# A change to a kernel

A Trainium2 kernel in raw Bass. Each change is traced through the code before it is run; then its result is given, and at the end why.

## The inputs

The reference program's inputs, by name, type and shape:

~~~text
x: float32 [6250, 128]
src: int32 [106250]
dst: int32 [106250]
edge_weight: float32 [106250]
L0_gnn_W1l: float32 [128, 128]
L0_gnn_b1l: float32 [128]
L0_gnn_W1r: float32 [128, 128]
L0_gnn_W2l: float32 [128, 128]
L0_gnn_b2l: float32 [128]
L0_gnn_W2r: float32 [128, 128]
L1_gnn_W_conv: float32 [128, 64]
L1_gnn_b_conv: float32 [64]
L1_gnn_W_lin: float32 [64, 128]
L1_gnn_b_lin: float32 [128]
L2_gnn_W1: float32 [128, 128]
L2_gnn_b1: float32 [128]
L2_gnn_W2: float32 [128, 128]
L2_gnn_b2: float32 [128]
L3_gnn_batch_ptr: int32 [11]
L3_gnn_W: float32 [3, 4, 128, 128]
L3_gnn_bias: float32 [3, 128]
L3_gnn_gamma: float32 [3, 128]
L3_gnn_beta: float32 [3, 128]
~~~

## The kernel

This version passes the check below. Parts that the changes do not touch are left out, as marked.

~~~python
import concourse.bass as bass
from concourse import mybir
from contextlib import ExitStack
import itertools
F32 = mybir.dt.float32
I32 = mybir.dt.int32
ALU = mybir.AluOpType
ACT = mybir.ActivationFunctionType
P = 128
N, D, E = 6250, 128, 106250
D1 = 64
TILES = -(-N // P)
# ... lines 13 to 20 left out
RING = 64
# ... lines 22 to 24 left out
GT = 7
GROUPS = TILES // GT
PAD_DST = 1 << 20
EPS = 1e-5
HOPS = 3
LAYERS = 3
# ... lines 31 to 34 left out
CHP = 36
STP = 39
MIX = 16
BIAS = 16
QS = 8
RB = 3
HOTS = 27
HB = 3
LEAD, TRAIL = 6, 8
GAP = 4
SLOTS = 6
UNIT = 4
ZQ = 2
NEAR = 40
WIDE = 680
WALK = 15
STG = 14
FH = 5
assert STP % HB == 0 and HOTS % HB == 0 and 2 * MIX + 4 == CHP and CHP + 3 == STP
KINDS = [0, 1, 2, 3, 4] + ["hop1", "hop2", "hop3"] * LAYERS
# ... lines 55 to 62 left out
class Split:
# ... lines 64 to 88 left out
    def group(self, pair):
        q = 0
        while sum(self.sparse[:q + 1]) <= 2 * pair:
# ... lines 92 to 96 left out
SPLITS = [FIRST] + [EARLY] * 4 + [LATE] * 9
CUT = 5
class Lanes:
    def __init__(self, chunk0, chunk1, laps, lo, hi):
# ... lines 101 to 103 left out
        assert self.lane % laps == 0 and NEAR < self.lap
# ... lines 105 to 109 left out
FROM = [SPLITS[max(a - 1, 0)] for a in range(STG)]
GROUP0 = [sum(p.ng for p in SPLITS[:a]) for a in range(STG + 1)]
BATCH0 = [sum(p.batches for p in SPLITS[:a]) for a in range(STG + 1)]
# ... lines 113 to 117 left out
DENSE_AT = {g: i for i, g in enumerate(DENSE)}
SPARSE_AT = {g: i for i, g in enumerate(SPARSE)}
MOST = max(p.pairs for p in SPLITS)
NS = TILES - 1
RBLOCKS = -(-((TILES + 1) // 2) // RB)
WINDOW = 40
# ... lines 124 to 133 stand in the diff
    first = slot if slot < MIX else MIX + 2 * (slot - MIX) if slot < MIX + 3 else slot + 3
    m = p.beat_of((pair * STP + first) // HB) * p.mm // p.beats
    k, m = divmod(m, 4 * TILES)
    ends = itertools.accumulate(o[3] * p.dense[k] for o in FROM[a].order)
    return k * FROM[a].ng + sum(e <= m for e in ends) - AHEAD_UNITS
def turning(beat):
    return [(a, r) for a in range(STG) if 0 <= beat - BEAT0[a] < 2 * SPLITS[a].beats
            for r in range(SPLITS[a].ng) if BEAT0[a] + SPLITS[a].turns[r] == beat]
def unit_turn(a, k, u):
    return UNIT0[a] + k * FROM[a].ng + u
def ln_turn(a, r):
# ... lines 145 to 151 stand in the diff
    return sum(SPLITS[i].ng for i in range(a) if turns_back(KINDS[i])) + r
ROWS = ["L0_gnn_b1l", "L0_gnn_b2l", "L1_gnn_b_lin", "L2_gnn_b1", "L2_gnn_b2"]
SQUARE = ["L0_gnn_W1l", "L0_gnn_W1r", "L0_gnn_W2l", "L0_gnn_W2r"]
def program(nc, A, out):
    ctx = ExitStack()
    with ctx:
        def sb(name, shape, dt=F32):
            return ctx.enter_context(nc.sbuf_tensor(name, shape, dt))
# ... lines 160 to 163 left out
        tables = [nc.dram_tensor(f"table{i}", (TILES * P, D), F32, kind="Internal").ap() for i in range(2)]
# ... lines 165 to 168 left out
        e_dst, e_src = (nc.dram_tensor(n, (EDGES,), I32, kind="Internal").ap() for n in ("e_dst", "e_src"))
        e_wgt = nc.dram_tensor("e_wgt", (EDGES,), F32, kind="Internal").ap()
        counts = nc.dram_tensor("counts", (len(EARLY.dense) * P, TILES * 512), F32, kind="Internal").ap()
        weights = nc.dram_tensor("weights", (len(LATE.dense) * P, TILES * 512), F32, kind="Internal").ap()
        x_kept = nc.dram_tensor("x_kept", (TILES, P, D), F32, kind="Internal").ap().rearrange("t p d -> p t d")
        xres = sb("xres", [P, TILES, D])
# ... lines 175 to 181 stand in the diff
        dmask = sb("dmask", [P, 2, TILES])
        ring_f = sb("ring_f", [P, CHP, D])
        tabs = ring_f[:, :, :].rearrange("p c d -> p (c d)")
        src_idx = tabs[:, 0:CG * P].bitcast(I32)
        dst_rel = tabs[:, CG * P:2 * CG * P]
# ... lines 187 to 191 left out
        first_dst = sb("first_dst", [1, 4], I32)
        bounds = sb("bounds", [1, 4])
        pad_i = sb("pad_i", [P, 66], I32)
        same = sb("same", [P, 2])
        lane_idx = [sb(f"lane_idx{i}", [P, p.lane], I32) for i, p in enumerate(LISTS)]
# ... lines 197 to 203 stand in the diff
        fits = sb("fits", [1, 5, PAIRS])
        fit = sb("fit", [1, 3])
        spare_i = sb("spare_i", [P, 3], I32)
        spare = sb("spare", [P, 2])
        off_f = sb("off_f", [P, 4, RBLOCKS])
        off_i = sb("off_i", [P, RBLOCKS], I32)
        d2sq = sb("d2sq", [P, TILES])
        room = sb("room", [P, SLOTS, UNIT * 512])
        rflat = room[:, :, :].rearrange("p s n -> p (s n)")
        ring = rflat[:, 0:RING * D].rearrange("p (r d) -> p r d", d=D)
        tb = rflat[:, RING * D:RING * D + GT * D].rearrange("p (t d) -> p t d", d=D)
        t = rflat[:, (RING + GT) * D:(RING + 2 * GT) * D].rearrange("p (t d) -> p t d", d=D)
        stage = sb("stage", [P, RING], I32)
        hot = sb("hot", [P, HOTS, P])
        zz = sb("zz", [P, 4 * GT, D])
# ... lines 219 to 229 left out
        w0 = sb("w0", [P, 4, D])
        wc = sb("wc", [P, D1])
        wlin = sb("wlin", [D1, D])
        bc = sb("bc", [D1, 1])
        w2 = sb("w2", [P, 2, D])
        w3 = sb("w3", [P, LAYERS * (HOPS + 1), D])
        rows = sb("rows", [P, len(ROWS), D])
        rows3 = sb("rows3", [P, 3, LAYERS, D])
        ident = sb("ident", [P, P])
# ... lines 239 to 241 left out
        iota = sb("iota", [P, P])
# ... lines 243 to 250 left out
        oflat = acc[:, :, :].rearrange("p t d -> p (t d)")
        step_f = oflat[:, 0:STEPS]
        step_i = oflat[:, 896:896 + STEPS].bitcast(I32)
        chunk_f = oflat[0:1, 1792:1792 + STEPS]
        chunk_i = oflat[0:1, 2688:2688 + STEPS].bitcast(I32)
        tile_f = oflat[0:1, 3584:3584 + STEPS]
# ... lines 257 to 265 left out
        lanes = [[rflat[:, at + i * p.width:at + (i + 1) * p.width] for i in range(n)]
                 for p, at, n in ((LISTS[0], 6784, 7), (LISTS[1], after0, 7))]
        assert after0 + 7 * LISTS[1].width <= SLOTS * UNIT * 512 and 7 * LISTS[2].width <= CHP * D
        lanes.append([tabs[:, i * LISTS[2].width:(i + 1) * LISTS[2].width] for i in range(7)])
        below = hot[:, 0:12, :].rearrange("p h d -> p (h d)")
        rows_at = RBLOCKS * P
        rows_d = tabs[:, 0:rows_at].rearrange("p (k e) -> p k e", e=P)
        rows_w = tabs[:, rows_at:2 * rows_at].rearrange("p (k e) -> p k e", e=P)
# ... lines 274 to 280 stand in the diff
        pO = pwide[:, 2048:3072]
        dense_bank = [pwide[:, i * 512:(i + 1) * 512] for i in range(2)]
        t_bank = [pwide[:, 1024 + i * 512:1536 + i * 512] for i in range(2)]
        o_bank = [pwide[:, 2048 + i * 512:2560 + i * 512] for i in range(2)]
        def names(text):
# ... lines 286 to 290 left out
        idx_staged, pe_step, hot_ready, acc_done = names("idx_staged pe_step hot_ready acc_done")
# ... lines 292 to 305 left out
        chunk_in = [sem(f"chunk_in{c}") for c in range(CHP)]
        unit_in = [sem(f"unit_in{i}") for i in range(SLOTS)]
        (unit_used, hot_built, batch_done, x_rdy, rows_out, z_done, f_zt_ps, f_zt_done, f_h_ps, f_h_done,
         lin_done, po_done, f_var, f_sd, xo_rdy, fin_rdy, f_chain, f_kept, f_back, f_out) = names(
            "unit_used hot_built batch_done x_rdy rows_out z_done f_zt_ps f_zt_done f_h_ps f_h_done "
            "lin_done po_done f_var f_sd xo_rdy fin_rdy f_chain f_kept f_back f_out")
# ... lines 312 to 351 left out
        def tiles_v(a):
            return tables[a % 2].rearrange("(t p) d -> p t d", p=P)
# ... lines 354 to 361 left out
        def uses_h(kind):
            return kind in (0, 1, "hop1")
        block = ctx.enter_context(nc.Block())
        @block.sync
        def _(sp):
# ... lines 367 to 373 left out
            def lane_load(to, a, p):
                whole_ = min((E - p.edge0) // p.lane, P)
                rest, n = E - p.edge0 - whole_ * p.lane, NEAR + 1
                rows_ = a[p.edge0:p.edge0 + whole_ * p.lane].rearrange("(p t) -> p t", t=p.lane)
                sp.dma_start(to[0:whole_, 0:p.lane], rows_).then_inc(lanes_in, 16)
                if whole_ == P:
                    rows_ = a[p.edge0 + p.lane:p.edge0 + (P + 1) * p.lane].rearrange("(p t) -> p t", t=p.lane)
                    sp.dma_start(to[:, p.lane:p.lane + n], rows_[:, 0:n]).then_inc(lanes_in, 16)
                    return
                sp.dma_start(to[0:whole_ - 1, p.lane:p.lane + n], rows_[1:whole_, 0:n]).then_inc(lanes_in, 16)
                last = a[E - rest:E].rearrange("(p t) -> p t", p=1)
                sp.dma_start(to[whole_ - 1:whole_, p.lane:p.lane + min(rest, n)], last[:, 0:min(rest, n)]).then_inc(lanes_in, 16)
                sp.dma_start(to[whole_:whole_ + 1, 0:rest], last).then_inc(lanes_in, 16)
# ... lines 387 to 393 left out
            for i, at in enumerate((LISTS[0].edge0, LISTS[1].edge0, (LISTS[0].edge0 // P + LISTS[0].lane) * P, LISTS[2].edge0)):
                sp.dma_start(first_dst[:, i:i + 1], d[at:at + 1].rearrange("(p e) -> p e", p=1)).then_inc(lanes_in, 16)
            for to, a, tail in ((e_dst, d, pad_i), (e_src, s, zflat.bitcast(I32)), (e_wgt, w, zflat)):
                sp.dma_start(to[0:E].rearrange("(p e) -> p e", p=50), a.rearrange("(p e) -> p e", p=50)).then_inc(e_out, 16)
                sp.dma_start(to[E:EDGES].rearrange("(p e) -> p e", p=P), tail[:, 0:66]).then_inc(e_out, 16)
# ... lines 399 to 406 left out
            def fast():
# ... lines 408 to 415 left out
                for a in range(STG):
# ... lines 417 to 420 left out
                    for k, w in enumerate(SPLITS[a].dense):
# ... lines 422 to 425 left out
                        for u in range(FROM[a].ng):
                            n = unit_turn(a, k, u)
                            first, nb = FROM[a].order[u][2], FROM[a].order[u][3]
# ... lines 429 to 432 left out
                            to = room[:, n % SLOTS, 0:nb * w * P].rearrange("p (b n) -> p b n", b=nb)
                            sp.dma_start(to, of[:, first:first + nb, 0:w * P]).then_inc(unit_in[n % SLOTS], 16)
                sp.wait_ge(f_out, (LATE.ng + (LATE.dense[-1] > 1)) * 16)
            def whole(way):
# ... lines 437 to 449 left out
                def dense(way, a, kind, layer):
                    rows_in = {0: hcur, 1: acc, 2: acc, 3: acc, "hop1": ring, "hop2": ring}.get(kind)
                    with sp.Fori(0, GROUPS) as g:
# ... lines 453 to 455 left out
                        sp.dma_start(table_v[:, bass.ds(g * GT, GT), :], from_).then_inc(table_done, 16)
# ... lines 457 to 478 left out
        def _(pool):
            pool.iota(iota_i[:, :], pattern=[[1, P]], base=0, channel_multiplier=0).then_inc(g_const, 1)
            pool.iota(ci[:, :], pattern=[[P, CG]], base=0, channel_multiplier=1).then_inc(g_const, 1)
            pool.iota(step_i, pattern=[[1, STEPS]], base=0, channel_multiplier=0).then_inc(g_const, 1)
            pool.memset(ones[:, :], 1.0).then_inc(g_const, 1)
            pool.memset(ident[:, :], 0.0).then_inc(g_const, 1)
# ... lines 485 to 487 left out
            def scatter(which, i):
# ... lines 489 to 494 left out
                at = q * p.lap + r
                pool.indirect_dma_start(
                    out=m, out_offset=bass.IndirectOffsetOnAxis(ap=lane_idx[which][:, at:at + 1], axis=0),
                    in_=lane_val[which][:, at:at + 1], in_offset=None).then_inc(scattered[q], 16)
            def fast():
# ... lines 500 to 517 left out
                for a, p in enumerate(SPLITS):
                    rows_from = A["x"] if a == 0 else tables[a % 2]
                    if a:
                        pool.wait_ge(rows_out, GROUP0[a] * 16)
# ... lines 522 to 524 left out
                    for c in range(p.pairs * CHP):
                        pair, slot = divmod(c, CHP)
                        if PAIR0[a] + pair > 0:
                            freed = (PAIR0[a] + pair - 1) * STP + last_step(slot)
                            pool.wait_ge(batch_done, freed // HB + 1)
# ... lines 530 to 550 left out
            def gather(way, a, kind, layer):
# ... lines 552 to 557 left out
                def lap(it, n):
                    for s in range(0, n, SUB):
                        pool.wait_ge(pe_step, way.step(a) + it * RING + (s + SUB - NQ))
                        if s % NQ == 0:
                            pool.wait_ge(idx_staged, a * (way.chunks // NQ) + it * (RING // NQ) + (s // NQ + 1))
# ... lines 563 to 567 left out
                laps, rest = divmod(way.chunks, RING)
# ... lines 569 to 574 left out
        def _(act):
            for i, n in enumerate(SQUARE):
# ... lines 577 to 583 left out
            for i, n in enumerate(ROWS):
                act.dma_start(rows[:, i, :], A[n].partition_broadcast(P)).then_inc(in_w, 16)
            for i, n in enumerate(("bias", "gamma", "beta")):
# ... lines 587 to 600 left out
            def post(a, r):
                kind, G, p = KINDS[a], GROUP0[a] + r, SPLITS[a]
                _, sparse_, first, w, k = p.order[r]
                bank = pstep[SPARSE_AT[a, k] % 2] if sparse_ else dense_bank[DENSE_AT[a, k] % 2]
                cols = slice(first, first + w)
                x_to = x_of(a + 1)
                if sparse_:
                    act.wait_ge(batch_done, BATCH0[a] + sum(p.sparse[:k + 1]) // 2 * STP // HB)
                else:
                    act.wait_ge(unit_used, unit_turn(a, k + 1, 0))
# ... lines 611 to 630 stand in the diff
                        act.wait_ge(lin_done, G - 1)
                    for j in range(w):
                        ins = act.activation(z4[:, j, :], bank[:, j * P:(j + 1) * P], ACT.Copy,
                                             scale=scale[:, first + j:first + j + 1])
                    ins.then_inc(z_done, 1)
                    act.wait_ge(f_zt_ps, turn_no(a, r) + 1)
                    if G >= 2:
                        act.wait_ge(lin_done, G - 1)
                    ins = act.activation(zT, t_bank[0][:, 0:w * P], ACT.Copy)
                    if uses_h(kind):
                        ins = act.activation(hT, t_bank[1][:, 0:w * P], ACT.Copy)
                    ins.then_inc(f_zt_done, 1)
                if kind == 2:
                    act.wait_ge(f_h_ps, r + 1)
                    act.activation(hT4[G % 2][0:D1, 0:w, :].rearrange("p t d -> p (t d)"), t_bank[1][0:D1, 0:w * P],
                                   ACT.Relu, bias=bc[:, :]).then_inc(f_h_done, 1)
                if kind in (1, 2, 4, "hop3"):
                    act.wait_ge(f_var, ln_turn(a, r) + 1)
                    act.activation(sd[:, 0:w], sd[:, 0:w], ACT.Sqrt).then_inc(f_sd, 1)
                if a == STG - 1:
# ... lines 651 to 653 left out
                    if first + w == TILES:
                        act.dma_start(out[(TILES - 1) * P:N, :], x_to[0:LAST, TILES - 1, :]).then_inc(f_out, 16)
                        cols = slice(first, TILES - 1)
                    if cols.stop > first:
                        act.dma_start(out_v[:, cols, :], x_to[:, cols, :]).then_inc(f_out, 16)
                    return
                if kind in ("hop1", "hop2"):
                    return
                act.wait_ge(xo_rdy, xo_turn(a, r) + 1)
                if kind == 0:
                    ins = act.activation(x_to[:, cols, :], t4[G % 2][:, 0:w, :], ACT.Relu)
                else:
                    after = dinv[:, 1, :] if kind in (4, "hop3") else dinv[:, 0, :]
                    for j in range(w):
                        if kind == 3:
                            ins = act.activation(x_to[:, first + j, :], t4[G % 2][:, j, :], ACT.Relu,
                                                 scale=after[:, first + j:first + j + 1])
                        else:
                            ins = act.activation(x_to[:, first + j, :], xres[:, first + j, :], ACT.Copy,
                                                 scale=after[:, first + j:first + j + 1])
                ins.then_inc(x_rdy, 1)
                if kind == 4:
                    act.dma_start(x_kept[:, cols, :], xres[:, cols, :]).then_inc(f_kept, 16)
                act.wait_ge(x_rdy, G + 1)
                act.dma_start(tiles_v(a + 1)[:, cols, :], x_to[:, cols, :]).then_inc(rows_out, 16)
# ... lines 679 to 683 left out
            def dense(way, a, kind, layer):
# ... lines 685 to 687 left out
                def quarter(a, it, q):
                    act.wait_ge(pe_step, way.step(a) + it * RING + ((q + 1) * NQ - RING))
                    act.sem_inc(act_go, 1)
                    act.activation(stage[:, q * NQ:(q + 1) * NQ], src_idx[:, bass.ds(it * RING + q * NQ, NQ)],
                                   ACT.Copy).then_inc(idx_staged, 1)
# ... lines 693 to 697 left out
                laps, rest = divmod(way.chunks, RING)
# ... lines 699 to 704 left out
                scale = scale_of(kind)
                def scaled(g):
                    for j in range(GT):
                        ins = act.activation(zin[:, j, :], acc[:, bass.ds(g * GT + j, 1), :], ACT.Copy,
                                             scale=scale[:, bass.ds(g * GT + j, 1)])
# ... lines 710 to 729 left out
                def norm(g):
                    first = {1: 0, 2: 1, 4: 2}.get(kind)
# ... lines 732 to 742 left out
                with act.Fori(0, GROUPS - 2) as g:
# ... lines 744 to 757 left out
        def _(pe):
            pe.wait_ge(g_const, 6)
            pe.wait_ge(v_begun, 1)
            pe.matmul(pstep[1][:, 2:3 + NS], ones[:, :], begun[:, :], start=True, stop=True)
            pe.wait_ge(v_same, 2)
            pe.matmul(pstep[1][0:1, 0:1], same[:, 0:1], ones[:, 0:1], start=True, stop=False)
            pe.matmul(pstep[1][0:1, 0:1], same[:, 1:2], ones[:, 0:1], start=False, stop=True).then_inc(p_flag, 1)
            pe.wait_ge(in_w, 16 * (10 + len(ROWS) + 3))
            for i in range(4):
                last = pe.transpose(pstep[0][:, i * P:(i + 1) * P], wraw[:, i, :], ident[:, :])
            last.then_inc(p_tabs, 1)
            slots = [pe.alloc_register(f"pe_slot{j}") for j in range(BODY)]
            def tables_and_degrees():
                pe.wait_ge(fast_rows, (2 * RBLOCKS + 3) * 16)
                pe.wait_ge(v_walk, 1)
                for k in range(RBLOCKS):
                    n = min(RB * CHP, (PAIRS - 1 - k * RB) * CHP + MIX + 3)
                    at = k // 4 * 512 + k % 4 * RB * CHP
                    pe.transpose(pwide[:, at:at + n], rows_df[0:n, k, :], ident[0:n, 0:n])
                    last = pe.transpose(pwide[:, 1536 + at:1536 + at + n], rows_w[0:n, k, :], ident[0:n, 0:n])
                    if k * RB < MOST:
# ... lines 779 to 791 stand in the diff
                    for k in range(CG):
                        pe.matmul(pT[:, half * 512:half * 512 + STEPS // 2], ones[:, :],
                                  ge[:, k, half * (STEPS // 2):(half + 1) * (STEPS // 2)], start=(k == 0), stop=(k == CG - 1))
                for s in range(CG):
                    n = min(P, STEPS - s * P)
# ... lines 797 to 801 left out
                for k in range(CG):
                    last = pe.transpose(pO[:, k * P:(k + 1) * P], snat[:, k, :], ident[:, :])
                last.then_inc(p_tabs, 1)
                pe.wait_ge(v_walk, 2)
                for k in range(CG):
                    last = pe.transpose(pT[:, k * P:(k + 1) * P], dstep[:, k, :], ident[:, :])
                last.then_inc(p_tabs, 1)
                for k in range(CG):
                    last = pe.transpose(pT[:, 1024 + k * P:1024 + (k + 1) * P], wstep[:, k, :], ident[:, :])
                last.then_inc(p_tabs, 1)
                pe.sem_inc(pe_step, STEP0)
                pe.wait_ge(v_tabs, 1)
                with pe.Fori(0, STEPS // BODY) as it:
                    for j in range(BODY):
                        if j % BATCH == 0:
                            pe.wait_ge(hot_ready, it * (BODY // BATCH) + (j // BATCH + 1))
                            pe.sem_inc(pe_go, 1)
                            pe.wait_ge(acc_done, it * BODY + (ACC0 + j - (BATCH - 1)))
                            pe.sem_inc(pe_go, 1)
                        o = pstep[j // BATCH % 2][:, j % BATCH * 2:j % BATCH * 2 + 2]
                        pe.matmul(o[:, 0:1], hot[:, j, :], ones[:, 0:1], start=True, stop=True)
                        pe.matmul(o[:, 1:2], hot[:, j, :], wgt[:, bass.ds(it * BODY + j, 1)], start=True, stop=True
                                  ).then_inc(pe_step, 1)
            def step(way, a, it, j, gathers):
                if j % BATCH == 0:
                    pe.wait_ge(hot_ready, way.built(a) + it * (BODY // BATCH) + (j // BATCH + 1))
                    pe.wait_ge(acc_done, way.added(a) + it * BODY + (j - (BATCH - 1)))
                if gathers:
                    pe.wait_ge(landed[j % NQ], (a * (way.chunks // NQ) + it + j // NQ + 1) * 16)
                pe.sem_inc(pe_go, 1)
                slot = pe.snap(slots[j], min_val=0, max_val=RING - 1)
                pe.matmul(pstep[j // BATCH % 2][:, j % BATCH * D:(j % BATCH + 1) * D], hot[:, j, :],
                          ring[:, bass.ds(slot, 1), :], start=True, stop=True).then_inc(pe_step, 1)
# ... lines 835 to 870 left out
            def sweep(a, p, m):
                k = min(m // (4 * TILES), len(p.dense) - 1)
                w, at = p.dense[k], DENSE_AT[a, k]
# ... lines 874 to 878 left out
                first, nb, n = FROM[a].order[u][2], FROM[a].order[u][3], unit_turn(a, k, u)
# ... lines 880 to 884 left out
                if o == 0 and j == 0:
                    if k == 0 and a:
                        pe.wait_ge(x_rdy, GROUP0[a - 1] + u + 1)
# ... lines 888 to 895 left out
                else:
                    ins = pe.matmul(bank[:, j * P:(j + 1) * P], room[:, n % SLOTS, (o * w + j) * P:(o * w + j + 1) * P],
                                    x_of(a)[:, first + o, :], start=begins, stop=ends and not own)
                if ends and own:
                    ins = selves(a, bank, p.ns + 4 * k, w)
                if o == nb - 1 and (KINDS[a] in FLIPPED or j == w - 1):
                    ins.then_inc(unit_used, 1)
            def selves(a, bank, first, w):
                for i in range(w):
                    own = x_of(a)[:, first + i, :]
                    ins = pe.matmul(bank[:, i * P:(i + 1) * P], *((own, ident[:, :]) if KINDS[a] in FLIPPED else (ident[:, :], own)),
                                    start=False, stop=i == w - 1)
                return ins
            def edges(a, p, batch, n):
                pair, i = divmod(batch * HB + n, STP)
                c, side, fresh = step_of(i)
                q = p.group(pair)
                first, w, at = sum(p.sparse[:q]), p.sparse[q], SPARSE_AT[a, q]
                j = 2 * pair + side - first
                bank = pstep[at % 2]
                begins, ends = 2 * pair == first and i == 0, 2 * pair + 2 == first + w and i == STP - 1
                own = KINDS[a] in (2, 3, 4)
                if n == 0:
                    pe.wait_ge(hot_built, BATCH0[a] + batch + 1)
                if begins and at >= 2:
                    b, qb = SPARSE[at - 2]
                    pe.wait_ge(z_done, GROUP0[b] + SPLITS[b].rank[1, qb] + 1)
                if fresh:
                    pe.wait_ge(chunk_in[c], (PAIR0[a] + pair + 1) * 16)
                one, row = hot[:, ((BATCH0[a] + batch) * HB + n) % HOTS, :], ring_f[:, c, :]
                ins = pe.matmul(bank[:, j * P:(j + 1) * P], *((row, one) if KINDS[a] in FLIPPED else (one, row)),
                                start=begins, stop=ends and not own)
                if ends and own:
                    ins = selves(a, bank, first, w)
                if n == HB - 1:
                    ins.then_inc(batch_done, 1)
# ... lines 932 to 942 stand in the diff
                        ins = pe.transpose(t_bank[1][:, j * P:(j + 1) * P], h[:, first + j, :], ident[:, :])
                ins.then_inc(f_zt_ps, 1)
            def hidden(a, r):
                G, w = GROUP0[a] + r, SPLITS[a].order[r][3]
                pe.wait_ge(f_zt_done, turn_no(a, r) + 1)
                pe.matmul(t_bank[1][0:D1, 0:w * P], wc[:, :], zT4[G % 2][:, 0:w, :].rearrange("p t d -> p (t d)"),
                          start=True, stop=True).then_inc(f_h_ps, 1)
            def mixed(a, r):
# ... lines 951 to 957 stand in the diff
                if G >= 2:
                    pe.wait_ge(po_done, G - 1)
                for j in range(w):
# ... lines 961 to 968 stand in the diff
                        ins = pe.matmul(o, z, w2[:, kind - 3, :], start=True, stop=True)
                    else:
                        k, of = int(kind[3]), layer * (HOPS + 1)
                        if k == 1:
                            pe.matmul(t_bank[1][:, j * P:(j + 1) * P], h, w3[:, of, :], start=True, stop=True)
                        ins = pe.matmul(o, z, w3[:, of + k, :], start=True, stop=True)
                ins.then_inc(lin_done, 1)
            def dense(way, a, kind, layer):
                walk(way, a, True, 0, CHUNKS // NQ)
                walk(way, a, False, CHUNKS // NQ, STEPS // NQ)
                n = 2 * GT if uses_h(kind) else GT
                with pe.Fori(0, GROUPS) as g:
                    pe.wait_ge(z_ready, a * GROUPS + g + 1)
                    pe.sem_inc(pe_go, 1)
                    for j in range(n):
                        last = pe.transpose(pT[:, j * P:(j + 1) * P], zin[:, j, :], ident[:, :])
# ... lines 985 to 995 left out
                    for j in range(GT):
                        o = pO[:, j * P:(j + 1) * P]
                        z, h = zT[:, j, :], zT[:, GT + j, :]
                        if kind in (0, 1):
                            last = pe.matmul(o, z, w0[:, 2 * kind, :], start=True, stop=False)
                            last = pe.matmul(o, h, w0[:, 2 * kind + 1, :], start=False, stop=True)
# ... lines 1002 to 1017 left out
        def _(dve):
            V = nc.vector
            count = [0]
            def link(ins):
                count[0] += 1
                ins.then_inc(v_chain, 1)
                dve.wait_ge(v_chain, count[0])
# ... lines 1025 to 1118 left out
            for lo in range(CG):
                at = [n for n, w in enumerate(BOUNDS) if w[0] == lo]
                if at:
                    V.memset(from_[:, at[0] + 1:at[-1] + 2], float(lo * P * P))
            for (lo, hi) in sorted(set(BOUNDS)):
                at = [n for n, w in enumerate(BOUNDS) if w == (lo, hi)]
# ... lines 1125 to 1162 left out
            link(V.tensor_scalar(off_f[:, 0, 2:3], off_f[:, 0, 2:3], float(-CHP), None, ALU.mult))
            link(V.tensor_tensor(off_f[:, 0, 2:3], off_f[:, 0, 2:3], number[:, 0:1], ALU.add))
            link(V.tensor_scalar(off_f[:, 0, 2:3], off_f[:, 0, 2:3], float(P), None, ALU.mult))
            for k in range(RBLOCKS):
                at = [begun[:, min(2 * RB * k + 2 * i, NS):min(2 * RB * k + 2 * i, NS) + 1] for i in range(3)]
                V.tensor_tensor(off_f[:, 1, k:k + 1], at[1], at[0], ALU.subtract)
                link(V.tensor_tensor(off_f[:, 2, k:k + 1], at[2], at[1], ALU.subtract))
# ... lines 1170 to 1172 left out
                link(V.tensor_tensor(off_f[:, 1, k:k + 1], off_f[:, 1, k:k + 1], at[0], ALU.add))
# ... lines 1174 to 1177 left out
            link(V.tensor_scalar(flag[:, 0:1], bounds[:, 0:1], float(LISTS[0].lo), None, ALU.is_lt))
            for col, at, op in ((1, LISTS[1].lo, ALU.is_lt), (2, LISTS[0].hi, ALU.is_ge), (3, LISTS[2].lo, ALU.is_lt)):
                link(V.tensor_scalar(flag[:, 1:2], bounds[:, col:col + 1], float(at), None, op))
                link(V.tensor_tensor(flag[:, 0:1], flag[:, 0:1], flag[:, 1:2], ALU.mult))
            for col, least in ((0, NS), (1, NS), (2, PAIRS)):
                link(V.tensor_scalar(flag[:, 1:2], fit[:, col:col + 1], least - 0.5, None, ALU.is_ge))
                link(V.tensor_tensor(flag[:, 0:1], flag[:, 0:1], flag[:, 1:2], ALU.mult))
            link(V.tensor_scalar(flag[:, 3:4], pstep[1][0:1, 0:1], 0.5, None, ALU.is_lt))
# ... lines 1186 to 1191 left out
            link(V.tensor_copy(w0[:, :, :].rearrange("p w d -> p (w d)"), pstep[0][:, :]))
            common = count[0]
            def tables():
                dve.wait_ge(fast_rows, (2 * RBLOCKS + 3) * 16)
                last = MIX + 3
                V.tensor_copy(rows_df[0:RB * CHP, 0:RBLOCKS - 1, :], rows_d[0:RB * CHP, 0:RBLOCKS - 1, :].bitcast(I32))
                V.tensor_copy(rows_df[0:last, RBLOCKS - 1, :], rows_d[0:last, RBLOCKS - 1, :].bitcast(I32))
# ... lines 1199 to 1230 stand in the diff
                V.memset(chunk_idx[:, :], 0)
                dve.sem_inc(post_done, 1)
                dve.sem_inc(tb_free, 1)
                dve.sem_inc(acc_done, ACC0)
                link(V.memset(chunk_col[:, :], 1.0))
# ... lines 1236 to 1241 left out
                link(V.tensor_scalar(base_col[:, :], base_col[:, :], float(TILES - 1), None, ALU.min))
# ... lines 1243 to 1256 left out
                link(V.tensor_tensor(tile_f, step_f[0:1, :], chunk_f, ALU.subtract))
# ... lines 1258 to 1262 left out
                link(V.tensor_tensor(base_col[:, :], number[:, :], chunk_col[:, :], ALU.subtract))
                link(V.tensor_scalar(base_col[:, :], base_col[:, :], float(P), None, ALU.mult))
# ... lines 1265 to 1275 left out
                V.memset(degs[:, :, :], 0.0).then_inc(acc_done, 1)
# ... lines 1277 to 1286 left out
            def walk_start(weighted):
                for j in range(2 * BATCH):
                    ins = build(0, j, weighted)
                    if j % BATCH == BATCH - 1:
                        ins.then_inc(hot_ready, 1)
            def walk(stepped, added, lo, hi, weighted, to_all, width):
                with dve.Fori(lo, hi) as it:
                    for q in range(0, BODY, 4):
                        dve.load(tiles[q % 8:q % 8 + 4], tile_row[0:1, bass.ds(it * BODY + q, 4)])
                        for j in range(q, q + BATCH):
                            ins = build(it, j + 2 * BATCH, weighted)
                            if j % BATCH == BATCH - 1:
                                ins.then_inc(hot_ready, 1)
                            tile = dve.snap(tiles[j % 8], min_val=0, max_val=TILES - 1)
                            if j == q:
                                dve.wait_ge(pe_step, stepped + it * BODY + (j + BATCH))
                            dve.wait_ge(acc_done, added + it * BODY + (j + 1))
                            dve.sem_inc(dve_go, 1)
                            to = to_all[:, bass.ds(tile, 1), :]
                            c = j % BATCH * width
                            V.tensor_tensor(to, to, pstep[j // BATCH % 2][:, c:c + width].rearrange("p (a d) -> p a d", a=1),
                                            ALU.add).then_inc(acc_done, 1)
                dve.wait_ge(acc_done, added + (hi * BODY + 1))
# ... lines 1310 to 1328 left out
            def then(ins):
                fast_count[0] += 1
                ins.then_inc(f_chain, 1)
                dve.wait_ge(f_chain, fast_count[0])
            def fast():
                tables()
                V.memset(lanes[2][1].bitcast(I32), PAD_DST)
# ... lines 1336 to 1339 left out
                link(V.tensor_tensor(d2sq[:, :], dinv[:, 1, :], dinv[:, 1, :], ALU.mult))
# ... lines 1341 to 1345 left out
                for a, p in enumerate(SPLITS):
                    for batch in range(p.batches):
                        n = BATCH0[a] + batch
                        if n >= HOTS // HB:
                            dve.wait_ge(batch_done, n - HOTS // HB + 1)
                        for i in range(HB):
                            ins = one_hot(a, batch * HB + i)
                        ins.then_inc(hot_built, 1)
                        due(n)
                for n in range(BATCH0[STG], BATCH0[STG] + FH + 1):
                    due(n)
            def due(n):
                for a, p in enumerate(SPLITS):
                    for r in range(p.ng):
                        if BATCH0[a] + p.moved_on(r) == n:
                            post(a, r)
# ... lines 1362 to 1371 stand in the diff
                first, w = SPLITS[a].order[r][2], SPLITS[a].order[r][3]
                layer = (a - STAGES) // HOPS
                sl = slice(first, first + w)
                xo, tt = xres[:, sl, :], t4[G % 2][:, 0:w, :]
                po = o_bank[G % 2][:, 0:w * P].rearrange("p (t d) -> p t d", d=D)
                if G >= 2:
                    dve.wait_ge(x_rdy, min(G - 1, GROUP0[STG - 1]))
                if kind in (1, 2, 4, "hop2"):
# ... lines 1380 to 1395 stand in the diff
                    return
                if kind == "hop1" and layer == 0:
                    dve.wait_ge(f_kept, SPLITS[STAGES - 1].ng * 16)
                if kind in ("hop1", "hop2"):
# ... lines 1400 to 1411 stand in the diff
                turn = ln_turn(a, r)
                spread_of(tt, w, turn)
                if kind == "hop3":
                    gamma, beta = rows3[:, 1, layer:layer + 1, :], rows3[:, 2, layer:layer + 1, :]
                    for j in range(w):
                        ins = V.scalar_tensor_tensor(tt[:, j, :], tt[:, j, :], mv[:, j, 0:1], gamma[:, 0, :],
                                                     ALU.subtract, ALU.mult)
                    then(ins)
                    for j in range(w):
                        ins = V.scalar_tensor_tensor(tt[:, j, :], tt[:, j, :], rstd[:, j:j + 1], beta[:, 0, :],
                                                     ALU.mult, ALU.add)
                    then(ins)
                    ins = V.tensor_scalar(xo, tt, 0.0, None, ALU.max)
                else:
                    for j in range(w):
                        ins = V.tensor_scalar(xo[:, j, :], tt[:, j, :], mv[:, j, 0:1], rstd[:, j:j + 1],
                                              ALU.subtract, ALU.mult)
# ... lines 1429 to 1432 left out
                then(ins)
                dve.wait_ge(f_back, 16)
                x3 = x_of(a + 1)
                then(V.tensor_tensor(tt, xo, x3[:, sl, :], ALU.add))
                spread_of(tt, w, turn + 1)
                for j in range(w):
                    ins = V.tensor_scalar(x3[:, first + j, :], tt[:, j, :], mv[:, j, 0:1], rstd[:, j:j + 1],
                                          ALU.subtract, ALU.mult)
                ins.then_inc(fin_rdy, 1)
                dve.wait_ge(fin_rdy, r + 1)
            def spread_of(tt, w, turn):
                for j in range(w):
                    ins = V.bn_stats(stats[:, j, :], tt[:, j, :])
                then(ins)
# ... lines 1447 to 1457 left out
            def dense(way, a, kind, layer):
                if kind in (0, "hop1"):
                    V.memset(acc[:, :, :], 0.0).then_inc(acc_done, 1)
                else:
                    dve.sem_inc(acc_done, 1)
# ... lines 1463 to 1472 left out
                scale = scale_of(kind)
# ... lines 1474 to 1483 left out
                def finished(g):
                    G = a * GROUPS + g
# ... lines 1486 to 1494 left out
                    po = pO[:, 0:GT * P].rearrange("p (t d) -> p t d", t=GT)
                    if kind == "hop1":
                        V.tensor_tensor(outacc[:, sl, :], po, hcur[:, sl, :], ALU.add).then_inc(post_done, 1)
                    elif kind == "hop2":
                        V.tensor_tensor(outacc[:, sl, :], outacc[:, sl, :], po, ALU.add).then_inc(post_done, 1)
# ... lines 1500 to 1509 left out
                    else:
                        chained(V.tensor_tensor(t[:, :, :], po, (outacc if kind == "hop3" else xres)[:, sl, :], ALU.add))
                        dve.sem_inc(post_done, 1)
                        first = {1: 0, 2: 1, 4: 2}.get(kind)
# ... lines 1514 to 1576 left out
            def final():
                total = STAGES + LAYERS * HOPS
                for g in range(GROUPS):
                    G = g + total * GROUPS
# ... lines 1581 to 1609 left out
~~~

## The check

Each version is built for the chip and then run in the instruction-level simulator with its race detector on. The run must end, and the outputs must be finite and agree with the reference within bounds. A version can fail by a data race, a semaphore race, a deadlock, NaN or inf, wrong values, a read of memory that it has not written, or a refusal by the build. The simulator fills memory that was never written with NaN and refuses most reads of bytes that still belong to an earlier tile.

## Change 1, to the kernel above

~~~diff
--- before.py
+++ after.py
@@ -124,10 +124,9 @@
 PAIRS = (TILES + 1) // 2
 EDGES = E + 66 * P
 BOUNDS = [(max(0, 17 * P * n - 1500) // (P * P), min((17 * P * n + 1500) // (P * P), CG - 1)) for n in range(1, TILES)]
-DEGREE = [(p, c, side) for p in range(PAIRS)
-          for c, side in [(c, 0) for c in range(WALK)] + [(c, i) for c in range(WALK, MIX + 3) for i in range(2)]
-          + [(c, 1) for c in range(MIX + 3, CHP)] if 2 * p + side < TILES]
-DBATCHES = -(-len(DEGREE) // HB)
+SPAN = CHP - WALK
+WB = SPAN // HB
+assert SPAN % HB == 0 and SPAN <= HOTS and SPAN >= MIX + 3
 AHEAD_UNITS = 6
 def pace(a, c):
     p, (pair, slot) = SPLITS[a], divmod(c, CHP)
@@ -145,7 +144,7 @@
     return sum(SPLITS[i].ng for i in (1, 2, 4, 7, 10) if i < a) + (r * 2 if a == STG - 1 else r)
 def xo_turn(a, r):
     return sum(SPLITS[i].ng for i in (0, 1, 2, 3, 4, 7, 10) if i < a) + r
-FLIPPED = (3, 4, "hop1", "hop2", "hop3")
+FLIPPED = (0, 1, 3, 4, "hop1", "hop2", "hop3")
 def turns_back(kind):
     return kind not in (3, 4, "hop3")
 def turn_no(a, r):
@@ -175,7 +174,8 @@
         hcur = sb("hcur", [P, TILES, D])
         outacc = xres
         acc = sb("acc", [P, TILES, D])
-        degs = sb("degs", [P, TILES, 2])
+        deg_sums = sb("deg_sums", [P, TILES + 1, 2])
+        degs = deg_sums[:, 1:TILES + 1, :]
         rcnt = sb("rcnt", [P, TILES])
         dinv = sb("dinv", [P, 2, TILES])
         dtmp = sb("dtmp", [P, 2, TILES])
@@ -197,7 +197,8 @@
         lane_val = [sb(f"lane_val{i}", [P, p.lane]) for i, p in enumerate(LISTS)]
         f_src = sb("f_src", [P, MOST * CHP], I32)
         f_wgt = sb("f_wgt", [P, MOST * CHP])
-        f_dst = sb("f_dst", [P, PAIRS, CHP + MIX + 3 - WALK])
+        f_dst = sb("f_dst", [P, TILES, SPAN])
+        f_dst_flat = f_dst[:, :, :].rearrange("p t c -> p (t c)")
         begun = sb("begun", [P, NS + 1])
         from_ = sb("from_", [P, NS + 1])
         over = sb("over", [1, 2, NS])
@@ -274,7 +275,7 @@
         rows_s = tabs[:, 2 * rows_at:2 * rows_at + 3 * P].rearrange("p (k e) -> p k e", e=P)
         rows_df = tabs[:, 2 * rows_at + 3 * P:3 * rows_at + 3 * P].rearrange("p (k e) -> p k e", e=P)
         rows_sf = tabs[:, 3 * rows_at + 3 * P:3 * rows_at + 6 * P].rearrange("p (k e) -> p k e", e=P)
-        degree_of = oflat[:, 1792:1792 + 2 * PAIRS * CHP].rearrange("p (c a) -> p c a", a=2)
+        degree_of = oflat[:, 1792:1792 + 2 * TILES * SPAN].rearrange("p (c a) -> p c a", a=2)
         pstep = [pb(f"pstep{i}", [P, 512]) for i in range(2)]
         pwide = pb("pwide", [P, 3072])
         pT = pwide[:, 0:2048]
@@ -611,20 +612,23 @@
                 zT = zT4[G % 2][:, 0:w, :].rearrange("p t d -> p (t d)")
                 hT = hT4[G % 2][:, 0:w, :].rearrange("p t d -> p (t d)")
                 if kind in FLIPPED:
-                    act.wait_ge(lin_done, G - 1)
+                    if G >= 2:
+                        act.wait_ge(lin_done, G - 1)
                     act.activation(zT, bank[:, 0:w * P], ACT.Copy).then_inc(z_done, 1)
                     if turns_back(kind):
                         act.wait_ge(f_zt_ps, turn_no(a, r) + 1)
-                        for j in range(w):
-                            ins = act.activation(x_to[:, first + j, :], t_bank[0][:, j * P:(j + 1) * P], ACT.Copy,
-                                                 scale=d2sq[:, first + j:first + j + 1])
-                        ins.then_inc(x_rdy, 1)
-                        if kind == "hop1":
+                        if kind in ("hop1", "hop2"):
+                            for j in range(w):
+                                ins = act.activation(x_to[:, first + j, :], t_bank[0][:, j * P:(j + 1) * P], ACT.Copy,
+                                                     scale=d2sq[:, first + j:first + j + 1])
+                            ins.then_inc(x_rdy, 1)
+                        if uses_h(kind):
                             act.activation(hT, t_bank[1][:, 0:w * P], ACT.Copy).then_inc(f_zt_done, 1)
                         else:
                             act.sem_inc(f_zt_done, 1)
-                        act.wait_ge(x_rdy, G + 1)
-                        act.dma_start(tiles_v(a + 1)[:, cols, :], x_to[:, cols, :]).then_inc(rows_out, 16)
+                        if kind in ("hop1", "hop2"):
+                            act.wait_ge(x_rdy, G + 1)
+                            act.dma_start(tiles_v(a + 1)[:, cols, :], x_to[:, cols, :]).then_inc(rows_out, 16)
                 else:
                     scale = scale_of(kind)
                     if r == 0 and a:
@@ -779,13 +783,18 @@
                         at = 1024 + (k + 1) * RB * CHP
                         last = pe.transpose(pwide[:, at:at + n], rows_sf[0:n, k, :], ident[0:n, 0:n])
                 last.then_inc(p_fast, 1)
-                for i, (p, c, side) in enumerate(DEGREE):
-                    if i % HB == 0:
-                        pe.wait_ge(hot_ready, i // HB + 1)
-                    ins = pe.matmul(pstep[0][:, 4 * p + 2 * side:4 * p + 2 * side + 2], hot[:, i % HOTS, :],
-                                    degree_of[:, p * CHP + c, :], start=i == 0, stop=i == len(DEGREE) - 1)
-                    if i % HB == HB - 1 or i == len(DEGREE) - 1:
-                        ins.then_inc(pe_step, 1)
+                pe.sem_inc(pe_step, WB)
+                with pe.Fori(0, TILES) as it:
+                    for j in range(SPAN):
+                        if j == 0:
+                            pe.wait_ge(acc_done, it + 1)
+                        if j % HB == 0:
+                            pe.wait_ge(hot_ready, it * WB + (j // HB + 1))
+                        ins = pe.matmul(pstep[0][:, 0:2], hot[:, j, :],
+                                        degree_of[:, bass.ds(it * SPAN + j, 1), :].rearrange("p c a -> p (c a)"),
+                                        start=j == 0, stop=j == SPAN - 1)
+                        if j % HB == HB - 1:
+                            ins.then_inc(pe_step, 1)
             def general():
                 pe.wait_ge(p_walk, 1)
                 for half in range(2):
@@ -932,11 +941,12 @@
             def turned(a, r):
                 G, first, w = GROUP0[a] + r, SPLITS[a].order[r][2], SPLITS[a].order[r][3]
                 pe.wait_ge(z_done, G + 1)
-                if KINDS[a] == "hop1" and r:
+                if uses_h(KINDS[a]) and (r or KINDS[a] == 1):
                     pe.wait_ge(po_done, G)
                 z = zT4[G % 2] if KINDS[a] in FLIPPED else z4
                 for j in range(w):
-                    ins = pe.transpose(t_bank[0][:, j * P:(j + 1) * P], z[:, j, :], ident[:, :])
+                    if KINDS[a] not in (0, 1):
+                        ins = pe.transpose(t_bank[0][:, j * P:(j + 1) * P], z[:, j, :], ident[:, :])
                 if uses_h(KINDS[a]):
                     h = xres if KINDS[a] == "hop1" else x_of(a)
                     for j in range(w):
@@ -951,7 +961,7 @@
                 G, w, kind = GROUP0[a] + r, SPLITS[a].order[r][3], KINDS[a]
                 layer = (a - STAGES) // HOPS
                 pe.wait_ge(z_done, G + 1)
-                if kind not in FLIPPED or kind == "hop1":
+                if kind not in FLIPPED or uses_h(kind):
                     pe.wait_ge(f_zt_done, turn_no(a, r) + 1)
                 if kind == 2:
                     pe.wait_ge(f_h_done, r + 1)
@@ -961,8 +971,8 @@
                     o = o_bank[G % 2][:, j * P:(j + 1) * P]
                     z, h = zT4[G % 2][:, j, :], hT4[G % 2][:, j, :]
                     if kind in (0, 1):
-                        pe.matmul(o, z, w0[:, 2 * kind, :], start=True, stop=False)
-                        ins = pe.matmul(o, h, w0[:, 2 * kind + 1, :], start=False, stop=True)
+                        pe.matmul(t_bank[1][:, j * P:(j + 1) * P], h, w0[:, 2 * kind + 1, :], start=True, stop=True)
+                        ins = pe.matmul(o, z, w0[:, 2 * kind, :], start=True, stop=True)
                     elif kind == 2:
                         ins = pe.matmul(o, hT4[G % 2][0:D1, j, :], wlin[:, :], start=True, stop=True)
                     elif kind in (3, 4):
@@ -1199,32 +1209,33 @@
                 V.tensor_copy(rows_sf[0:RB * CHP, :, :], rows_s[0:RB * CHP, :, :].bitcast(I32)).then_inc(v_walk, 1)
                 dve.wait_ge(v_walk, 1)
                 V.memset(degree_of[:, :, 0], 1.0)
+                V.memset(f_dst[:, TILES - 1, :], float(PAD_DST))
+                link(V.memset(degree_of[:, (TILES - 1) * SPAN:TILES * SPAN, 1], 0.0))
                 dve.wait_ge(p_fast, 1)
                 V.tensor_copy(f_src[:, :], pwide[:, 1024 + RB * CHP:1024 + RB * CHP + MOST * CHP])
                 V.tensor_copy(f_wgt[:, :], pwide[:, 1536:1536 + MOST * CHP])
-                for k in range(RBLOCKS):
-                    n = min(RB * CHP, (PAIRS - 1 - k * RB) * CHP + MIX + 3)
-                    at = 1536 + k // 4 * 512 + k % 4 * RB * CHP
-                    V.tensor_copy(degree_of[:, k * RB * CHP:k * RB * CHP + n, 1], pwide[:, at:at + n])
-                for p in range(PAIRS):
+                for t in range(TILES):
+                    p, side = divmod(t, 2)
                     k = p // RB
-                    at = k // 4 * 512 + k % 4 * RB * CHP + p % RB * CHP
-                    ins = V.tensor_scalar(f_dst[:, p, 0:MIX + 3], pwide[:, at:at + MIX + 3], float(2 * p * P), None, ALU.subtract)
-                    if p < PAIRS - 1:
-                        ins = V.tensor_scalar(f_dst[:, p, MIX + 3:CHP + MIX + 3 - WALK], pwide[:, at + WALK:at + CHP],
-                                              float((2 * p + 1) * P), None, ALU.subtract)
+                    n = SPAN if t < TILES - 1 else MIX + 3
+                    at = k // 4 * 512 + k % 4 * RB * CHP + p % RB * CHP + side * WALK
+                    V.tensor_copy(degree_of[:, t * SPAN:t * SPAN + n, 1], pwide[:, 1536 + at:1536 + at + n])
+                    ins = V.tensor_scalar(f_dst[:, t, 0:n], pwide[:, at:at + n], float(t * P), None, ALU.subtract)
                 link(ins)
             def degree_walk():
-                for n in range(DBATCHES):
-                    if n >= HOTS // HB:
-                        dve.wait_ge(pe_step, n - HOTS // HB + 1)
-                    for i in range(n * HB, min(n * HB + HB, len(DEGREE))):
-                        p, c, side = DEGREE[i]
-                        col = c + (MIX + 3 - WALK) * side
-                        ins = V.tensor_scalar(hot[:, i % HOTS, :], iota[:, :], f_dst[:, p, col:col + 1], None, ALU.is_equal)
-                    ins.then_inc(hot_ready, 1)
-                dve.wait_ge(pe_step, DBATCHES)
-                link(V.tensor_copy(degs[:, :, :].rearrange("p t c -> p (t c)"), pstep[0][:, 0:2 * TILES]))
+                with dve.Fori(0, TILES) as it:
+                    for b in range(WB):
+                        dve.wait_ge(pe_step, it * WB + (b + 1))
+                        for j in range(b * HB, (b + 1) * HB):
+                            ins = V.tensor_scalar(hot[:, j, :], iota[:, :], f_dst_flat[:, bass.ds(it * SPAN + j, 1)], None,
+                                                  ALU.is_equal)
+                        ins.then_inc(hot_ready, 1)
+                        if b == 1:
+                            dve.wait_ge(pe_step, it * WB + WB)
+                            V.tensor_copy(deg_sums[:, bass.ds(it, 1), :],
+                                          pstep[0][:, 0:2].rearrange("p (a d) -> p a d", a=1)).then_inc(acc_done, 1)
+                dve.wait_ge(pe_step, (TILES + 1) * WB)
+                link(V.tensor_copy(deg_sums[:, TILES, :], pstep[0][:, 0:2]))
             def general():
                 V.memset(snat_i, 0)
                 V.memset(wnat, 0.0).then_inc(w_nat, 1)
@@ -1362,10 +1373,10 @@
             def one_hot(a, s):
                 pair, i = divmod(s, STP)
                 c, side, _ = step_of(i)
-                col, to = c + (MIX + 3 - WALK) * side, hot[:, (BATCH0[a] * HB + s) % HOTS, :]
+                col, to = c - WALK * side, hot[:, (BATCH0[a] * HB + s) % HOTS, :]
                 if a < STAGES:
-                    return V.tensor_scalar(to, iota[:, :], f_dst[:, pair, col:col + 1], None, ALU.is_equal)
-                return V.tensor_scalar(to, iota[:, :], f_dst[:, pair, col:col + 1], f_wgt[:, pair * CHP + c:pair * CHP + c + 1],
+                    return V.tensor_scalar(to, iota[:, :], f_dst[:, 2 * pair + side, col:col + 1], None, ALU.is_equal)
+                return V.tensor_scalar(to, iota[:, :], f_dst[:, 2 * pair + side, col:col + 1], f_wgt[:, pair * CHP + c:pair * CHP + c + 1],
                                        ALU.is_equal, ALU.mult)
             def post(a, r):
                 kind, G = KINDS[a], GROUP0[a] + r
@@ -1380,16 +1391,17 @@
                     row = rows3[:, 0, layer:layer + 1, :] if kind == "hop2" else rows[:, kind:kind + 1, :]
                     then(V.tensor_tensor(xo, xo, row.broadcast_to([P, w, D]), ALU.add))
                 dve.wait_ge(lin_done, G + 1)
+                rest = t_bank[1][:, 0:w * P].rearrange("p (t d) -> p t d", d=D)
                 def scaled_sum(to, more):
                     for j in range(w):
                         ins = V.scalar_tensor_tensor(to[:, j, :], po[:, j, :], scale_of(kind)[:, first + j:first + j + 1],
                                                      more(j), ALU.mult, ALU.add)
                     return ins
                 if kind in (0, 3):
-                    if kind == 3:
-                        ins = scaled_sum(tt, lambda j: rows[:, 3, :])
-                    else:
-                        ins = V.tensor_tensor(tt, po, rows[:, kind:kind + 1, :].broadcast_to([P, w, D]), ALU.add)
+                    ins = scaled_sum(tt, lambda j: rows[:, kind, :])
+                    if kind == 0:
+                        then(ins)
+                        ins = V.tensor_tensor(tt, rest, tt, ALU.add)
                     ins.then_inc(xo_rdy, 1)
                     dve.wait_ge(xo_rdy, xo_turn(a, r) + 1)
                     dve.sem_inc(po_done, 1)
@@ -1400,12 +1412,16 @@
                     ins = scaled_sum(xo, lambda j: xo[:, j, :])
                     if kind == "hop1":
                         then(ins)
-                        ins = V.tensor_tensor(xo, t_bank[1][:, 0:w * P].rearrange("p (t d) -> p t d", d=D), xo, ALU.add)
+                        ins = V.tensor_tensor(xo, rest, xo, ALU.add)
                     ins.then_inc(po_done, 1)
                     dve.wait_ge(po_done, G + 1)
                     return
                 if kind in FLIPPED:
-                    scaled_sum(tt, lambda j: xo[:, j, :]).then_inc(po_done, 1)
+                    ins = scaled_sum(tt, lambda j: xo[:, j, :])
+                    if kind == 1:
+                        then(ins)
+                        ins = V.tensor_tensor(tt, rest, tt, ALU.add)
+                    ins.then_inc(po_done, 1)
                 else:
                     V.tensor_tensor(tt, po, xo, ALU.add).then_inc(po_done, 1)
                 dve.wait_ge(po_done, G + 1)
~~~

### Trace

1. The hunks, in order.
 - Constants: `DEGREE` and `DBATCHES` go; `SPAN` = 36-15 = 21, `WB` = 7.
 - `FLIPPED` gains kinds 0 and 1.
 - `deg_sums` [P,50,2], with `degs` as its view 1..49.
 - `f_dst` becomes [P,49,21] and gets a flat view.
 - `degree_of` becomes 2*49*21 = 2058 columns of `oflat`.
 - ACT `post`: the flipped branch serves kinds 0 and 1, and `hT` is copied under `uses_h`.
 - PE degree loop: rolled, in `pstep[0][:, 0:2]`, using `pe_step`, `acc_done`, `hot_ready`.
 - PE `turned` and `mixed`: kinds 0 and 1 skip the z transposes, and h@W goes to `t_bank[1]`.
 - DVE `tables`, `degree_walk`, `one_hot`, `post`: new indices, and `rest` read from `t_bank[1]`.

2. Asserts and extents. TILES = 49, PAIRS = 25, RBLOCKS = 9. 21 % 3 = 0, 21 <= 27 and 21 >= 19 all hold. `degree_of` ends at 1792+2058 = 3850, inside `acc`'s 6272 columns. It now reaches 258 columns past 3592, over `tile_f` at 3584; the printed uses of that alias are in the general path. SBUF growth is 29 columns for `f_dst` and 2 for `deg_sums`, 124 bytes per partition.

3. Are the table columns written before use? Tile t reads `at = k // 4 * 512 + k % 4 * RB * CHP + p % RB * CHP + side * WALK`. Tile 0 reads 0..20; tile 1 reads 15..35; tile 47 (p=23, k=7) reads from 512+324+72+15 = 923 to 943; tile 48 (p=24, k=8) reads 1024..1042 with n = 19. PE's last block transposes n = min(108, 0+19) = 19 columns at 1024 and at 2560, so each read is covered. Columns 19 and 20 of tile 48 come from the `PAD_DST` and 0.0 memsets, whose `link` completes before the overwrites. No unwritten byte is left.

4. Do the two extra chunks per even tile alter a degree? For side 0, chunks 19 and 20 were not walked before because they hold only the odd tile's edges; their relative destinations are 128 or more, so `is_equal` with iota 0..127 gives zero. For side 1 the chunks are 15..35, the old set. The edge walk's index was c+4 on side 1 in the old layout and is c-15 in the new one, both naming chunk c. Counts and values agree.

5. Degree loop by hand. PE does `pe.sem_inc(pe_step, WB)`, giving 7. DVE at it=0 waits for 1..7, met at once, and builds hot slots 0..20. At b=1 it waits for 7 and copies `pstep[0][:, 0:2]`, left by the `wraw` transposes and so written, into spare row 0; `acc_done` becomes 1. PE it=0 waits for `acc_done >= 1`, then `hot_ready` 1..7, and raises `pe_step` to 14.
 At it=1, b=0 waits for 8 (slots 0..2 read) and b=1 waits for 14, so tile 0's sum is finished and lands in `deg_sums` row 1, which is `degs` 0. PE it=1 waits for `acc_done >= 2`, so its first matmul follows that copy.
 At it=48 the copy takes tile 47 to row 48. The end wait is 50*7 = 350, and PE's total is 7+343 = 350; row 49 receives tile 48.

6. Can that loop hang, or two engines meet in bank `pstep[0]`? DVE at it+1, b=1 needs all PE groups of it, which need the hot builds and the copy of it only; these precede it in DVE's program. PE at it+1 needs the copy, whose waits need only trip it. No cycle exists. The copy stands between `pe_step` 7*(it+1) and PE's next start, so bank accesses alternate as the Trainium skill's PSUM page demands for two engines in one bank and quadrant. The initial sequencer increment cannot mix with matmul increments: the first matmul needs `acc_done` 1, which DVE gives only after 7 was seen.

7. Is the same-engine read of `degs` safe? The VectorE page of the Trainium skill says the automatic `DRAIN` after every DVE op does not cover a same-engine read after a write. The row-48 copy raised `acc_done` to 49, PE waited for it, and DVE then waited for 350; the row-49 copy is linked. All rows are ordered.

8. Register-valued waits in the new loops are followed directly by engine instructions, while other printed loops put `pe.sem_inc(pe_go, 1)` or `dve_go` between. Does the omission break order? A wait still precedes the instruction in its queue, and `pe_go` has no printed waiter. The Trainium skill does not say that such a pair is refused. This stays a residual doubt, without evidence of failure.

9. Kinds 0 and 1 on ACT. `zT4[G % 2]` is overwritten only after `lin_done >= G-1`, so mixed(G-2) is done; G = 0 and 1 need no wait. `turns_back` is true for both, so ACT waits for `f_zt_ps`, copies `hT` and raises `f_zt_done` once. The hop-only `x_rdy` and `rows_out` are fenced by `if kind in ("hop1", "hop2")`, so the later common lines raise each once. No count doubles.

10. On PE, `turned` with kind 0 leaves the z loop empty, but the h loop binds `ins` for `f_zt_ps`. `mixed` waits for `f_zt_done` because `uses_h(kind)`, so ACT has read `t_bank[1]` before h@W overwrites it. Both matmuls are single-shot; `lin_done` rides on the last, and the tensor engine page of the Trainium skill says matmuls complete in program order. So `rest` is whole when DVE sees `lin_done >= G+1`.

11. Is `rest` overwritten early? Next group: `turned` waits for `po_done >= G`, for every r > 0 and for kind 1's r = 0. Kind 0 raises `po_done` after `xo_rdy`; kind 1 raises it on the add that reads `rest`. Kind 2's first `hidden` has no such wait, but stage 2's aggregation needs stage 1's x: `pool.wait_ge(rows_out, GROUP0[a] * 16)` holds the gathers, and rows leave after `xo_rdy`, later than the read.
 Does the new wait deadlock if turned(r) came before mixed(r-1)? ACT's post(r-1) already waits for `xo_rdy`, which needs lin_done(r-1), before ACT can give z_done(r), so mixed(r-1) had to come first already.

12. Arithmetic. Flipping makes the bank (aggregate)^T, unscaled; po = aggregate@W by destination row, so scaling rows afterward equals scaling z first. Kind 0: po*scale + bias + rest. Kind 1: po*scale + (xres + bias) + rest. Each DVE instruction has one PSUM tensor, within the one-PSUM-input limit, and `then` separates dependent pairs. The dense flipped branch (lines 888 to 895) is left out; the printed `unit_used` rule keys on `FLIPPED`.

13. Weighing. No printed line yields a certain fault. The riskiest new access is the DVE read of `rest` in `t_bank[1]`, closed by `pe.wait_ge(po_done, G)` in `turned`. The remaining doubt is the register waits without the `go` increments and the unseen dense branch. The forecast is a pass.

Verdict before the run: it passes the check (chance of passing: 73 in 100).

### Result

The version passed the check. It also gave the right result on a Trainium2 chip.

## Why change 1 passed

A near version failed with a data race:

~~~text
RaceCondition: Single-core race (core 0)
WRITE(acc) without proper synchronization with prior op WRITE(acc) which is DVE instruction #569, but this WRITE is only synchronized with DVE instructions through #566.
Prior Instruction I-60744 : DVE Memset out=[dt.float32@acc_set+3809:[[6272, 128], [2, 21]]] mode=Const constant=0 
Current Instruction I-60844 : DVE TensorCopy out=[dt.float32@acc_set+3809:[[6272, 128], [2, 19]]] in=[dt.float32@pwide_set+2560:[[3072, 128], [1, 19]]] 
~~~

From that version to this one:

~~~diff
--- before.py
+++ after.py
@@ -1211,5 +1211,5 @@
                 V.memset(degree_of[:, :, 0], 1.0)
                 V.memset(f_dst[:, TILES - 1, :], float(PAD_DST))
-                V.memset(degree_of[:, (TILES - 1) * SPAN:TILES * SPAN, 1], 0.0)
+                link(V.memset(degree_of[:, (TILES - 1) * SPAN:TILES * SPAN, 1], 0.0))
                 dve.wait_ge(p_fast, 1)
                 V.tensor_copy(f_src[:, :], pwide[:, 1024 + RB * CHP:1024 + RB * CHP + MOST * CHP])
~~~

The most fragile place is tile 48's tail. `V.memset(degree_of[:, (TILES - 1) * SPAN:TILES * SPAN, 1], 0.0)` writes 21 weights, then `V.tensor_copy(degree_of[:, t * SPAN:t * SPAN + n, 1], ...)` rewrites the first 19 on the same engine. The wrapping `link(...)` makes DVE wait on `v_chain` for the memset before going on.

The near version differs only there. Its message gives column 3809 = 1792 + 2*48*21 + 1, a 21-element memset and a 19-element copy from `pwide` 2560 = 1536 + 1024: exactly this pair. The memset is #569, and the copy was synchronized only through #566. Three memsets stand after the `rows_sf` copy, so #566 is likely that copy, which raises `v_walk`. `dve.wait_ge(p_fast, 1)` cannot help, because PE's signal depends on work before the memsets.

The deciding rule comes from the message: program order on DVE does not order two overlapping writes for the checker. The VectorE page measures only stale same-engine reads after writes; whether this write pair goes wrong on a chip was not run.

The other new sharing holds too: `pe.wait_ge(po_done, G)` guards `t_bank[1]`, and `acc_done` with `pe_step` guards `pstep[0]`.

The trace in hindsight. The forecast was right. Step 3 decided it: "whose `link` completes before the overwrites" names the very `link` that the near version lacks, though step 13 ranked the read of `rest` as riskier. Recounted: 3850, 258, 124 bytes, columns 923 to 943, 19 columns at 1024, waits 8, 14 and 350 all stand. Step 12 rested partly on left-out lines for the dense flipped branch, and step 8 left open the register waits without `pe_go` or `dve_go`; the pass settles both for this kernel in the simulator, and the right result on the chip agrees.

To carry over. When a change pre-fills a buffer's tail with a memset and a later instruction of the same Vector engine rewrites part of it, check for a semaphore wait that covers that memset, or an explicit drain, between the two, and check that the wait relied on there depends on the memset rather than only on earlier work.
